# A change to a kernel

A Trainium2 kernel in Tile for eight cores. Each change is traced through the code before it is run; then its result is given, and at the end why.

## The inputs

From the reference program:

~~~python
kernel_name = 'mk_seq_preln_d1_jaxref_r4_bbb792'
~~~

The reference program's inputs, by name, type and shape, before any split over the cores:

~~~text
L0_attn_x: bfloat16 [1, 2048, 512]
L0_attn_ln1_g: bfloat16 [512]
L0_attn_ln1_b: bfloat16 [512]
L0_attn_ln2_g: bfloat16 [512]
L0_attn_ln2_b: bfloat16 [512]
L0_attn_tm_decay: bfloat16 [512]
L0_attn_tm_first: bfloat16 [512]
L0_attn_tm_mk: bfloat16 [1, 1, 512]
L0_attn_tm_mv: bfloat16 [1, 1, 512]
L0_attn_tm_mr: bfloat16 [1, 1, 512]
L0_attn_Wk: bfloat16 [512, 512]
L0_attn_Wv: bfloat16 [512, 512]
L0_attn_Wr: bfloat16 [512, 512]
L0_attn_Wo: bfloat16 [512, 512]
L0_attn_cm_mk: bfloat16 [1, 1, 512]
L0_attn_cm_mr: bfloat16 [1, 1, 512]
L0_attn_Wkey: bfloat16 [2048, 512]
L0_attn_Wval: bfloat16 [512, 2048]
L0_attn_Wcr: bfloat16 [512, 512]
L0_ffn_w_gate_up: bfloat16 [4096, 512]
L0_ffn_w_down: bfloat16 [512, 2048]
~~~

## The kernel

This version passes the check below.

~~~python
import numpy as np
import concourse.bass as bass
from concourse import mybir
from concourse.libnrt import PhysicalAddress, get_dma_mask_from_physical, logical_to_physical_core_id
from concourse.masks import make_identity
DT = mybir.dt.bfloat16
F32 = mybir.dt.float32
ALU = mybir.AluOpType
ACTF = mybir.ActivationFunctionType
EPS = 1e-5
G8 = [list(range(8))]
def input_shard_spec():
    return {}
def core_rank_and_root(arm):
    rank = arm.logical % 8
    root = logical_to_physical_core_id(arm.logical - rank, arm.node_id_4, trn_type="TRN2")
    return rank, PhysicalAddress.from_phys(root), get_dma_mask_from_physical(arm.pa.phys, root)
def kernel(tc, ins, outs):
    nc = tc.nc
    x = ins["L0_attn_x"]
    out = outs[0]
    with (
        tc.sbuf_pool(name="const", bufs=1) as cp,
        tc.sbuf_pool(name="wts", bufs=1) as wp,
        tc.sbuf_pool(name="acts", bufs=1) as ap,
        tc.sbuf_pool(name="work", bufs=2) as kp,
        tc.psum_pool(name="ps", bufs=8) as pp,
    ):
        ident = cp.tile([128, 128], DT, name="ident")
        make_identity(nc, ident[:])
        pid = nc.partition_id()
        def psum(name, shape=(128, 512), dt=F32):
            return pp.tile(list(shape), dt, name=name, tag="ps")
        mask_d = nc.inline_tensor(
            np.concatenate([np.zeros((1, 128)), np.ones((7, 128))]).astype(np.float32), name="mask_c"
        )
        xh = ap.tile([2, 512], DT, name="xh")
        xt = [ap.tile([128, 512], DT, name=f"x{h}") for h in range(2)]
        names = [["ln1_g", "ln1_b", "tm_mr", "tm_mv"], ["ln2_g", "ln2_b", "cm_mk", "cm_mr"]]
        prm = [cp.tile([16, 128], DT, name=f"prm{s}") for s in range(2)]
        def load_params(eng, s):
            for i, n in enumerate(names[s]):
                v = ins["L0_attn_" + n]
                v = v[:] if len(v.shape) == 1 else v[0, 0, :]
                eng.dma_start(out=prm[s][4 * i : 4 * i + 4, :], in_=v.rearrange("(c p) -> c p", p=128))
        nc.scalar.preload_act_table_set("silu_and_others")
        load_params(nc.scalar, 0)
        nc.sync.dma_start(out=xt[0][:], in_=x[0, bass.ds(pid * 256, 128), :])
        nc.sync.dma_start(out=xh[:], in_=x[0, bass.ds(((pid + 7) & 7) * 256 + 254, 2), :])
        nc.sync.dma_start(out=xt[1][:], in_=x[0, bass.ds(pid * 256 + 128, 128), :])
        mask = cp.tile([128, 1], F32, name="mask")
        nc.gpsimd.dma_start(out=mask[:], in_=mask_d[bass.ds(pid, 1), :].rearrange("a p -> p a"))
        load_params(nc.gpsimd, 1)
        nhalf = cp.tile([128, 1], F32, name="nhalf")
        nc.vector.memset(nhalf[:], -0.5)
        avg = cp.tile([128, 128], F32, name="avg")
        nc.vector.memset(avg[:], 1.0 / 512)
        warm = psum("warm")
        def warm_up(n):
            for i in range(n):
                nc.tensor.matmul(warm[:, 0:128], ident[:], ident[:], start=True, stop=True)
        def wt(name, src, rows, cols):
            t = wp.tile([128, cols // 128, rows], DT, name=name)
            nc.sync.dma_start_transpose(out=t[:], in_=src)
            return t
        wr = wt("wr", ins["L0_attn_Wr"][:, :], 512, 512)
        wv = wt("wv", ins["L0_attn_Wv"][:, :], 512, 512)
        wo = wt("wo", ins["L0_attn_Wo"][:, :], 512, 512)
        wkey = [wt(f"wkey{j}", ins["L0_attn_Wkey"][1024 * j : 1024 * j + 1024, :], 1024, 512) for j in range(2)]
        wcr = wt("wcr", ins["L0_attn_Wcr"][:, :], 512, 512)
        wval = [wt(f"wval{j}", ins["L0_attn_Wval"][:, 1024 * j : 1024 * j + 1024], 512, 1024) for j in range(2)]
        wg, wu = [], []
        for j in range(2):
            wg.append(wt(f"wg{j}", ins["L0_ffn_w_gate_up"][1024 * j : 1024 * j + 1024, :], 1024, 512))
            wu.append(wt(f"wu{j}", ins["L0_ffn_w_gate_up"][2048 + 1024 * j : 2048 + 1024 * j + 1024, :], 1024, 512))
        wd = [wt(f"wd{j}", ins["L0_ffn_w_down"][:, 1024 * j : 1024 * j + 1024], 512, 1024) for j in range(2)]
        ET = mybir.EngineType
        with tc.manual_schedule(engines={ET.PE, ET.DVE, ET.Activation, ET.Pool}):
            par, parm, mixb = [None] * 2, [None] * 2, [None] * 2
            def params(s):
                pps = psum("pps", (128, 16), DT)
                nc.tensor.transpose(pps[:], prm[s][:], ident[0:16, 0:16])
                mixb[s] = [None, None]
                return pps
            def keep_params(s, pps):
                par[s] = cp.tile([128, 16], F32, name=f"par{s}")
                nc.scalar.copy(par[s][:], pps[:])
            def mix_weights(s, i):
                mixb[s][i] = cp.tile([128, 4, 129], DT, name=f"mixb{s}{i}")
                nc.scalar.copy(
                    mixb[s][i][:], par[s][:, 8 + 4 * i : 12 + 4 * i].unsqueeze(2).to_broadcast([128, 4, 129])
                )
            def masked_params(s):
                parm[s] = cp.tile([128, 8], F32, name=f"parm{s}")
                nc.vector.tensor_scalar(parm[s][:], par[s][:, 0:8], mask[:], None, ALU.mult)
            def aggregate(st, n, nm):
                mv = kp.tile([128, 2], F32, name=f"mv{nm}")
                nc.vector.bn_aggr(mv[:n], st[:n].rearrange("p a b -> p (a b)"))
                return mv
            def moments(srcs, n, nm):
                st = kp.tile([128, len(srcs), 6], F32, name=f"st{nm}")
                for i, src in enumerate(srcs):
                    nc.vector.bn_stats(st[:n, i, :], src)
                return aggregate(st, n, nm)
            def stats(srcs, n, e, nm):
                return finish_stats(moments(srcs, n, nm), n, e, nm)
            def finish_stats(mv, n, e, nm):
                ve = kp.tile([128, 1], F32, name=f"ve{nm}")
                rs = kp.tile([128, 1], F32, name=f"rs{nm}")
                nc.vector.tensor_scalar(ve[:n], mv[:n, 1:2], e, None, ALU.add)
                nc.gpsimd.tensor_tensor(rs[:n], ve[:n], nhalf[:n], ALU.pow)
                return mv, rs
            def first_scale(mv, n, nm):
                ve = kp.tile([128, 1], F32, name=f"ve{nm}")
                rs = [kp.tile([128, 1], F32, name=f"rs{nm}{i}") for i in range(2)]
                nc.vector.tensor_scalar(ve[:n], mv[:n, 1:2], 1.0 + EPS, EPS * EPS, ALU.mult, ALU.add)
                nc.gpsimd.tensor_tensor(rs[0][:n], ve[:n], nhalf[:n], ALU.pow)
                return rs
            def second_scale(rs, mv, n, nm):
                ve = kp.tile([128, 1], F32, name=f"vf{nm}")
                nc.vector.tensor_scalar(ve[:n], mv[:n, 1:2], 0.25, 0.25 * EPS, ALU.mult, ALU.add)
                nc.gpsimd.tensor_tensor(rs[1][:n], ve[:n], nhalf[:n], ALU.pow)
            def act_moments(src, n, nm):
                junk = kp.tile([128, 512], F32, name=f"jk{nm}")
                tot = kp.tile([128, 1], F32, name=f"tot{nm}")
                neg = kp.tile([128, 1], F32, name=f"neg{nm}")
                ssq = kp.tile([128, 1], F32, name=f"ssq{nm}")
                mv = kp.tile([128, 2], F32, name=f"mv{nm}")
                nc.scalar.activation(junk[:n], src, ACTF.Identity, accum_out=tot[:n])
                nc.vector.tensor_scalar(neg[:n], tot[:n], -1.0 / 512, None, ALU.mult)
                nc.scalar.activation(junk[:n], src, ACTF.Square, bias=neg[:n], accum_out=ssq[:n])
                return tot, ssq, mv
            def act_moments_end(tot, ssq, mv, n):
                nc.vector.tensor_scalar(mv[:n, 1:2], ssq[:n], 1.0 / 512, None, ALU.mult)
                nc.vector.tensor_scalar(mv[:n, 0:1], tot[:n], 1.0 / 512, None, ALU.mult)
            def neg_mean(mv, rs, n, i, nm):
                t = kp.tile([128, 1], F32, name=f"nm{nm}")
                nc.vector.scalar_tensor_tensor(t[:n], mv[:n, 0:1], -1.0, rs[i][:n], ALU.mult, ALU.mult)
                return t
            def affine(dst, src, n, nmr, rs, i):
                nc.scalar.activation(dst, src, ACTF.Identity, bias=nmr[:n], scale=rs[i][:n])
            def normed(src, n, mv, rs, nm):
                z = kp.tile([128, 512], DT, name=f"z{nm}")
                nc.vector.tensor_scalar(z[:n], src, mv[:n, 0:1], rs[:n], ALU.subtract, ALU.mult)
                return z
            def flip(z, n):
                if n < 128:
                    zp = psum("zph", (128, 4, 2), DT)
                    for k in range(4):
                        nc.tensor.transpose(zp[:, k, 0:n], z[0:n, 128 * k : 128 * k + 128], ident[0:n, 0:n])
                    return zp
                zps = [psum("zp", (128, 2, 128), DT) for _ in range(2)]
                for k in range(4):
                    nc.tensor.transpose(zps[k // 2][:, k % 2, :], z[:, 128 * k : 128 * k + 128], ident[:])
                return zps
            def put(dst, c0, zps, s, between=()):
                if s is None:
                    nc.vector.tensor_copy(dst[:, 0:2, c0 : c0 + 128], zps[0][:])
                    nc.scalar.copy(dst[:, 2:4, c0 : c0 + 128], zps[1][:])
                    return
                p = par[s]
                todo = list(between)
                for k in (0, 2, 1, 3):
                    d, zk, g, b = dst[:, k, c0 : c0 + 128], zps[k // 2][:, k % 2, :], p[:, k : k + 1], p[:, 4 + k : 5 + k]
                    if k < 2:
                        nc.vector.tensor_scalar(d, zk, g, b, ALU.mult, ALU.add)
                        if todo:
                            todo.pop(0)()
                    else:
                        nc.scalar.activation(d, zk, ACTF.Identity, bias=b, scale=g)
            def cols(t, s, j, n):
                return t[s][:, 4 * j : 4 * j + 4].unsqueeze(2).to_broadcast([128, 4, n])
            def diff(d, h, c0, n):
                nc.vector.tensor_tensor(d[:, :, c0 : c0 + n], h[:, :, c0 + 1 : c0 + n + 1], h[:, :, c0 : c0 + n], ALU.subtract)
            def mix(dst, h, d, c0, n, mb, between=None):
                t = kp.tile([128, 4, 129], DT, name="mixt")
                nc.vector.tensor_tensor(t[:, :, 0:n], d[:, :, c0 : c0 + n], mb[:, :, 0:n], ALU.mult)
                if between:
                    between()
                nc.vector.tensor_tensor(dst[:, :, c0 : c0 + n], t[:, :, 0:n], h[:, :, c0 : c0 + n], ALU.add)
            hT = ap.tile([128, 4, 258], DT, name="hT")
            dT = ap.tile([128, 4, 257], DT, name="dT")
            mvT = ap.tile([128, 4, 257], DT, name="mvT")
            mrT = ap.tile([128, 4, 257], DT, name="mrT")
            rvT = ap.tile([128, 4, 257], DT, name="rvT")
            x0 = [ap.tile([128, 512], DT, name=f"x0_{h}") for h in range(3)]
            h2T = ap.tile([128, 4, 257], DT, name="h2T")
            d2T = ap.tile([128, 4, 256], DT, name="d2T")
            mkT = ap.tile([128, 4, 256], DT, name="mkT")
            mcT = ap.tile([128, 4, 256], DT, name="mcT")
            x2 = [ap.tile([128, 512], F32, name=f"x2_{h}") for h in range(2)]
            xx2 = [ap.tile([128, 512], F32, name=f"xx2_{h}") for h in range(2)]
            def proj(w, m, c0, n, nm, between=None):
                pss = [psum(nm, (128, 2, 256)) for _ in range(2)]
                for b in range(4):
                    if b == 2 and between:
                        between()
                    for k in range(4):
                        nc.tensor.matmul(
                            pss[b // 2][:, b % 2, 0:n],
                            w[:, k, 128 * b : 128 * b + 128],
                            m[:, k, c0 : c0 + n],
                            start=k == 0,
                            stop=k == 3,
                        )
                return pss
            def gate_r(rps, n, q):
                th = kp.tile([128, 2, 129], DT, name=f"th{q}")
                nc.scalar.activation(th[:, :, 0:n], rps[q][:, :, 0:n], ACTF.Tanh, scale=0.5)
                return [th]
            def gated(ths, vps, c0, n, between=None):
                for q in range(2):
                    if q and between:
                        between()
                    nc.vector.scalar_tensor_tensor(
                        rvT[:, 2 * q : 2 * q + 2, c0 : c0 + n], ths[q][:, :, 0:n], 1.0, vps[q][:, :, 0:n], ALU.add, ALU.mult
                    )
            def out_proj(h):
                c0 = 1 + 128 * h
                ops = [psum("op", (128, 256)) for _ in range(2)]
                for i in range(2):
                    f = slice(256 * i, 256 * i + 256)
                    nc.tensor.matmul(ops[i][:], ident[:], x0[h][:, f], start=True, stop=False)
                    for k in range(4):
                        nc.tensor.matmul(ops[i][:], rvT[:, k, c0 : c0 + 128], wo[:, k, f], start=False, stop=k == 3)
                return ops
            def ln2_moments(h, ops, st, i):
                nc.vector.bn_stats(st[:, i, :], ops[i][:])
                nc.scalar.copy(x2[h][:, 256 * i : 256 * i + 256], ops[i][:])
            warm_up(24)
            m0 = moments([xt[0][:]], 128, "a0")
            r0 = first_scale(m0, 128, "a0")
            toth, ssqh, mh = act_moments(xh[:], 2, "ah")
            keep_params(0, params(0))
            st1 = kp.tile([128, 1, 6], F32, name="sta1")
            nc.vector.bn_stats(st1[:, 0, :], xt[1][:])
            warm_up(14)
            z = normed(xt[0][:], 128, m0, r0[0], "a")
            zps = flip(z, 128)
            act_moments_end(toth, ssqh, mh, 2)
            rh = first_scale(mh, 2, "ah")
            m1 = aggregate(st1, 128, "a1")
            r1 = first_scale(m1, 128, "a1")
            warm_up(12)
            z = kp.tile([128, 512], DT, name="zh")
            def halo_columns():
                nc.vector.tensor_scalar(z[:2], xh[:], mh[:2, 0:1], rh[0][:2], ALU.subtract, ALU.mult)
            th0 = kp.tile([128, 4, 2], F32, name="th0")
            masked_params(0)
            put(hT, 2, zps, 0, [halo_columns])
            zph = flip(z, 2)
            warm_up(20)
            mix_weights(0, 0)
            nc.vector.tensor_tensor(th0[:], zph[:], cols(parm, 0, 0, 2), ALU.mult)
            second_scale(r0, m0, 128, "a0")
            nc.vector.tensor_tensor(hT[:, :, 0:2], th0[:], cols(parm, 0, 1, 2), ALU.add)
            diff(dT, hT, 0, 129)
            second_scale(rh, mh, 2, "ah")
            nm0 = neg_mean(m0, r0, 128, 1, "0")
            mix_weights(0, 1)
            mix(mrT, hT, dT, 0, 129, mixb[0][0])
            affine(x0[0][:], xt[0][:], 128, nm0, r0, 1)
            z = normed(xt[1][:], 128, m1, r1[0], "a")
            box = []
            rps0 = proj(wr, mrT, 0, 129, "rp", lambda: box.append(flip(z, 128)))
            zps = box[0]
            mix(mvT, hT, dT, 0, 129, mixb[0][1])
            nmh = neg_mean(mh, rh, 2, 1, "h")
            second_scale(r1, m1, 128, "a1")
            vps0 = proj(wv, mvT, 0, 129, "vp")
            ths0 = gate_r(rps0, 129, 0)
            put(hT, 130, zps, 0)
            ths0 += gate_r(rps0, 129, 1)
            affine(x0[2][:2], xh[:], 2, nmh, rh, 1)
            pps1 = params(1)
            diff(dT, hT, 129, 128)
            nm1 = neg_mean(m1, r1, 128, 1, "1")
            keep_params(1, pps1)
            affine(x0[1][:], xt[1][:], 128, nm1, r1, 1)
            t1 = kp.tile([128, 4, 129], DT, name="mixt")
            nc.vector.tensor_tensor(t1[:, :, 0:128], dT[:, :, 129:257], mixb[0][0][:, :, 0:128], ALU.mult)
            gated(ths0, vps0, 0, 129)
            nc.vector.tensor_tensor(mrT[:, :, 129:257], t1[:, :, 0:128], hT[:, :, 129:257], ALU.add)
            opA = out_proj(0)
            x0hp = flip(x0[2], 2)
            rps1 = proj(wr, mrT, 129, 128, "rp")
            ohp = psum("ohp", (128, 4))
            for b in range(4):
                for k in range(4):
                    nc.tensor.matmul(
                        ohp[:, b : b + 1], wo[:, k, 128 * b : 128 * b + 128], rvT[:, k, 0:1], start=k == 0, stop=k == 3
                    )
            stA = kp.tile([128, 2, 6], F32, name="stb0")
            mix(mvT, hT, dT, 129, 128, mixb[0][1], lambda: ln2_moments(0, opA, stA, 0))
            ln2_moments(0, opA, stA, 1)
            x0hT = kp.tile([128, 4], F32, name="x0hT")
            nc.vector.tensor_copy(x0hT[:], x0hp[:, :, 1])
            mA, rA = finish_stats(aggregate(stA, 128, "b0"), 128, 4 * EPS, "b0")
            x2h = kp.tile([128, 4], F32, name="x2h")
            sumh = kp.tile([128, 1], F32, name="sumh")
            meanh = psum("meanh", (128, 1))
            varh = psum("varh", (128, 1))
            dh = kp.tile([128, 4], F32, name="dh")
            sqh = kp.tile([128, 4], F32, name="sqh")
            ssh = kp.tile([128, 1], F32, name="ssh")
            zA = normed(x2[0][:], 128, mA, rA, "b")
            nc.vector.scalar_tensor_tensor(x2h[:], ohp[:], 1.0, x0hT[:], ALU.mult, ALU.add, accum_out=sumh[:])
            box = []
            def flip_and_mean():
                box.append(flip(zA, 128))
                nc.tensor.matmul(meanh[:], avg[:], sumh[:], start=True, stop=True)
            vps1 = proj(wv, mvT, 129, 128, "vp", flip_and_mean)
            zps = box[0]
            ths1 = gate_r(rps1, 128, 0) + gate_r(rps1, 128, 1)
            put(h2T, 1, zps, 1)
            nc.vector.tensor_scalar(dh[:], x2h[:], meanh[:], None, ALU.subtract)
            masked_params(1)
            nc.vector.scalar_tensor_tensor(sqh[:], dh[:], 1.0, dh[:], ALU.mult, ALU.mult, accum_out=ssh[:])
            nc.tensor.matmul(varh[:], avg[:], ssh[:], start=True, stop=True)
            mix_weights(1, 0)
            vareh = kp.tile([128, 1], F32, name="vareh")
            rsh = kp.tile([128, 1], F32, name="rsh")
            gated(ths1, vps1, 129, 128, lambda: nc.vector.tensor_scalar(vareh[:], varh[:], 4 * EPS, None, ALU.add))
            nc.gpsimd.tensor_tensor(rsh[:], vareh[:], nhalf[:], ALU.pow)
            opB = out_proj(1)
            nc.vector.scalar_tensor_tensor(sqh[:], dh[:], rsh[:], parm[1][:, 0:4], ALU.mult, ALU.mult)
            nc.vector.tensor_tensor(h2T[:, :, 0], sqh[:], parm[1][:, 4:8], ALU.add)
            diff(d2T, h2T, 0, 128)
            mix(mkT, h2T, d2T, 0, 128, mixb[1][0])
            stB = kp.tile([128, 2, 6], F32, name="stb1")
            for i in range(2):
                ln2_moments(1, opB, stB, i)
            mB, rB = finish_stats(aggregate(stB, 128, "b1"), 128, 4 * EPS, "b1")
            mix_weights(1, 1)
            mix(mcT, h2T, d2T, 0, 128, mixb[1][1])
            zB = normed(x2[1][:], 128, mB, rB, "b")
            kkT = ap.tile([128, 16, 256], DT, name="kkT")
            thc = [ap.tile([128, 512], F32, name=f"thc{h}") for h in range(2)]
            def key(h, j, late=None):
                for q in range(2):
                    kps = psum("kps")
                    for b4 in range(4):
                        b = 4 * q + b4
                        for k in range(4):
                            nc.tensor.matmul(
                                kps[:, 128 * b4 : 128 * b4 + 128],
                                wkey[j][:, k, 128 * b : 128 * b + 128],
                                mkT[:, k, 128 * h : 128 * h + 128],
                                start=k == 0,
                                stop=k == 3,
                            )
                    bb = 8 * j + 4 * q
                    if q and late:
                        late()
                    nc.scalar.activation(
                        kkT[:, bb : bb + 4, 128 * h : 128 * h + 128], kps[:].rearrange("p (b t) -> p b t", b=4), ACTF.Silu
                    )
            def recept(h):
                cps = psum("cps")
                for k in range(4):
                    nc.tensor.matmul(cps[:], mcT[:, k, 128 * h : 128 * h + 128], wcr[:, k, :], start=k == 0, stop=k == 3)
                nc.scalar.activation(thc[h][:], cps[:], ACTF.Tanh, scale=0.5)
            y = [ap.tile([128, 512], F32, name=f"y{h}") for h in range(2)]
            z3T = ap.tile([128, 4, 256], DT, name="z3T")
            def value(h, between=None):
                vps = psum("vps")
                for k in range(16):
                    if k == 13 and between:
                        between()
                    nc.tensor.matmul(
                        vps[:], kkT[:, k, 128 * h : 128 * h + 128], wval[k // 8][:, k % 8, :], start=k == 0, stop=k == 15
                    )
                return vps
            def ln3(h, vps):
                sk = kp.tile([128, 512], F32, name="sk")
                nc.vector.scalar_tensor_tensor(sk[:], thc[h][:], 1.0, vps[:], ALU.add, ALU.mult)
                nc.vector.scalar_tensor_tensor(y[h][:], sk[:], 0.5, xx2[h][:], ALU.mult, ALU.add)
                mv, rs = stats([y[h][:]], 128, EPS, "c%d" % h)
                return normed(y[h][:], 128, mv, rs, "c")
            key(0, 0, lambda: put(h2T, 129, flip(zB, 128), 1))
            diff(d2T, h2T, 128, 128)
            mix(mkT, h2T, d2T, 128, 128, mixb[1][0])
            key(0, 1)
            recept(0)
            mix(mcT, h2T, d2T, 128, 128, mixb[1][1])
            for h in range(2):
                nc.vector.scalar_tensor_tensor(xx2[h][:], x2[h][:], 0.5, xt[h][:], ALU.mult, ALU.add)
            key(1, 0)
            key(1, 1)
            vA = value(0)
            recept(1)
            zA = ln3(0, vA)
            vB = value(1, lambda: put(z3T, 0, flip(zA, 128), None))
            zB = ln3(1, vB)
            aT = ap.tile([128, 16, 256], DT, name="aT")
            def gated_up(h, j):
                for q in range(2):
                    gps = psum("gps")
                    ups = psum("ups")
                    for ps, w in ((gps, wg[j]), (ups, wu[j])):
                        for b4 in range(4):
                            b = 4 * q + b4
                            for k in range(4):
                                nc.tensor.matmul(
                                    ps[:, 128 * b4 : 128 * b4 + 128],
                                    w[:, k, 128 * b : 128 * b + 128],
                                    z3T[:, k, 128 * h : 128 * h + 128],
                                    start=k == 0,
                                    stop=k == 3,
                                )
                    sg = kp.tile([128, 512], DT, name="sg")
                    nc.scalar.activation(sg[:], gps[:], ACTF.Silu)
                    bb = 8 * j + 4 * q
                    nc.vector.tensor_tensor(
                        aT[:, bb : bb + 4, 128 * h : 128 * h + 128],
                        sg[:].rearrange("p (b t) -> p b t", b=4),
                        ups[:].rearrange("p (b t) -> p b t", b=4),
                        ALU.mult,
                    )
            pieces = [(0, 0, 512), (1, 0, 256), (1, 256, 256)]
            ov = out[0, :, :].rearrange("(r h p) f -> h p r f", r=8, h=2)
            every = [ap.tile([128, 8, n], DT, name=f"every{i}") for i, (h, c, n) in enumerate(pieces)]
            def down(h, c, n):
                dps = psum("dps")
                for k in range(16):
                    nc.tensor.matmul(
                        dps[:, 0:n],
                        aT[:, k, 128 * h : 128 * h + 128],
                        wd[k // 8][:, k % 8, c : c + n],
                        start=k == 0,
                        stop=k == 15,
                    )
                res = ap.tile([128, n], DT, name=f"res{h}{c}")
                nc.vector.tensor_tensor(res[:], dps[:, 0:n], y[h][:, c : c + n], ALU.add)
                return res
            gated_up(0, 0)
            zps = flip(zB, 128)
            put(z3T, 128, zps, None)
            gated_up(0, 1)
            gated_up(1, 0)
            res = [down(*pieces[0])]
            gated_up(1, 1)
            res += [down(*p) for p in pieces[1:]]
            with tc.collective(replica_groups=G8, shared_outs=[e[:] for e in every], sems=len(every)) as cc:
                for arm in tc.SwitchCoreId([ET.Pool, ET.SP]):
                    rank, root, engines = core_rank_and_root(arm)
                    for i, r in enumerate(res):
                        cc.remote_dma(
                            every[i][:, rank, :],
                            r[:],
                            remote_sem=cc.sems[i],
                            pid=root.pnc,
                            routing_id=root.rid,
                            dma_engine_mask=engines,
                        )
                    if rank == 0:
                        for i, (h, c, n) in enumerate(pieces):
                            arrivals = 0
                            for q in range(8):
                                src = logical_to_physical_core_id(arm.logical + q, arm.node_id_4, trn_type="TRN2")
                                arrivals += bin(get_dma_mask_from_physical(src, root.phys)).count("1")
                            cc.wait_inc(cc.sems[i], arrivals, acquire=[every[i][:]])
                            nc.sync.dma_start(out=ov[h][:, :, c : c + n], in_=every[i][:])
~~~

## The check

Each version is built for the chip and then run in the instruction-level simulator with its race detector on. The run must end, and the outputs must be finite and agree with the reference within bounds. A version can fail by a data race, a semaphore race, a deadlock, NaN or inf, wrong values, a read of memory that it has not written, or a refusal by the build. The simulator fills memory that was never written with NaN and refuses most reads of bytes that still belong to an earlier tile. Tile gives a tile its slot at its first write; tiles of one tag take their slots in the order in which the code first writes them, while other ready work may be reordered; a deadlock over slots is found when the kernel is built. The race detector takes semaphore waits and drains, with what follows from them, as order. Queue order serves between TensorE's matmuls and transposes, except in the row-tile case below; on another engine it does not order a compute instruction's write after an earlier compute instruction's read, whatever the distance. It also counts as data races, when nothing orders them, two engines on one PSUM bank and 32-partition quadrant, reads included; two matmuls from different row tiles of one tiling mode into one bank and quadrant; and two Pool instructions in which different Q7 cores both read or both write the same 16 partitions, the cores being counted from each operand's start partition. A wait on an engine's compute instruction covers its earlier compute instructions. Most reads of SBUF or PSUM bytes last written under another tensor's name are refused, padding included.

## Change 1, to the kernel above

~~~diff
--- before.py
+++ after.py
@@ -283,19 +283,12 @@
             nc.vector.tensor_tensor(mrT[:, :, 129:257], t1[:, :, 0:128], hT[:, :, 129:257], ALU.add)
             opA = out_proj(0)
             x0hp = flip(x0[2], 2)
-            rps1 = proj(wr, mrT, 129, 128, "rp")
             ohp = psum("ohp", (128, 4))
             for b in range(4):
                 for k in range(4):
                     nc.tensor.matmul(
                         ohp[:, b : b + 1], wo[:, k, 128 * b : 128 * b + 128], rvT[:, k, 0:1], start=k == 0, stop=k == 3
                     )
-            stA = kp.tile([128, 2, 6], F32, name="stb0")
-            mix(mvT, hT, dT, 129, 128, mixb[0][1], lambda: ln2_moments(0, opA, stA, 0))
-            ln2_moments(0, opA, stA, 1)
-            x0hT = kp.tile([128, 4], F32, name="x0hT")
-            nc.vector.tensor_copy(x0hT[:], x0hp[:, :, 1])
-            mA, rA = finish_stats(aggregate(stA, 128, "b0"), 128, 4 * EPS, "b0")
             x2h = kp.tile([128, 4], F32, name="x2h")
             sumh = kp.tile([128, 1], F32, name="sumh")
             meanh = psum("meanh", (128, 1))
@@ -303,35 +296,52 @@
             dh = kp.tile([128, 4], F32, name="dh")
             sqh = kp.tile([128, 4], F32, name="sqh")
             ssh = kp.tile([128, 1], F32, name="ssh")
-            zA = normed(x2[0][:], 128, mA, rA, "b")
+            x0hT = kp.tile([128, 4], F32, name="x0hT")
+            rps1 = proj(
+                wr, mrT, 129, 128, "rp", lambda: nc.tensor.matmul(meanh[:], avg[:], sumh[:], start=True, stop=True)
+            )
+            stA = kp.tile([128, 2, 6], F32, name="stb0")
+            mix(mvT, hT, dT, 129, 128, mixb[0][1], lambda: ln2_moments(0, opA, stA, 0))
+            ln2_moments(0, opA, stA, 1)
+            nc.vector.tensor_copy(x0hT[:], x0hp[:, :, 1])
+            mA = aggregate(stA, 128, "b0")
             nc.vector.scalar_tensor_tensor(x2h[:], ohp[:], 1.0, x0hT[:], ALU.mult, ALU.add, accum_out=sumh[:])
-            box = []
-            def flip_and_mean():
-                box.append(flip(zA, 128))
-                nc.tensor.matmul(meanh[:], avg[:], sumh[:], start=True, stop=True)
-            vps1 = proj(wv, mvT, 129, 128, "vp", flip_and_mean)
-            zps = box[0]
-            ths1 = gate_r(rps1, 128, 0) + gate_r(rps1, 128, 1)
-            put(h2T, 1, zps, 1)
+            mA, rA = finish_stats(mA, 128, 4 * EPS, "b0")
             nc.vector.tensor_scalar(dh[:], x2h[:], meanh[:], None, ALU.subtract)
             masked_params(1)
             nc.vector.scalar_tensor_tensor(sqh[:], dh[:], 1.0, dh[:], ALU.mult, ALU.mult, accum_out=ssh[:])
-            nc.tensor.matmul(varh[:], avg[:], ssh[:], start=True, stop=True)
+            zA = normed(x2[0][:], 128, mA, rA, "b")
+            box = []
+            def flip_and_var():
+                nc.tensor.matmul(varh[:], avg[:], ssh[:], start=True, stop=True)
+                box.append(flip(zA, 128))
+            ths1 = gate_r(rps1, 128, 0) + gate_r(rps1, 128, 1)
             mix_weights(1, 0)
+            vps1 = proj(wv, mvT, 129, 128, "vp", flip_and_var)
+            zps = box[0]
             vareh = kp.tile([128, 1], F32, name="vareh")
             rsh = kp.tile([128, 1], F32, name="rsh")
-            gated(ths1, vps1, 129, 128, lambda: nc.vector.tensor_scalar(vareh[:], varh[:], 4 * EPS, None, ALU.add))
+            nc.vector.tensor_scalar(vareh[:], varh[:], 4 * EPS, None, ALU.add)
             nc.gpsimd.tensor_tensor(rsh[:], vareh[:], nhalf[:], ALU.pow)
+            put(h2T, 1, zps, 1)
+            gated(
+                ths1,
+                vps1,
+                129,
+                128,
+                lambda: nc.vector.scalar_tensor_tensor(
+                    sqh[:], dh[:], rsh[:], parm[1][:, 0:4], ALU.mult, ALU.mult
+                ),
+            )
             opB = out_proj(1)
-            nc.vector.scalar_tensor_tensor(sqh[:], dh[:], rsh[:], parm[1][:, 0:4], ALU.mult, ALU.mult)
             nc.vector.tensor_tensor(h2T[:, :, 0], sqh[:], parm[1][:, 4:8], ALU.add)
+            mix_weights(1, 1)
             diff(d2T, h2T, 0, 128)
             mix(mkT, h2T, d2T, 0, 128, mixb[1][0])
             stB = kp.tile([128, 2, 6], F32, name="stb1")
             for i in range(2):
                 ln2_moments(1, opB, stB, i)
             mB, rB = finish_stats(aggregate(stB, 128, "b1"), 128, 4 * EPS, "b1")
-            mix_weights(1, 1)
             mix(mcT, h2T, d2T, 0, 128, mixb[1][1])
             zB = normed(x2[1][:], 128, mB, rB, "b")
             kkT = ap.tile([128, 16, 256], DT, name="kkT")
~~~

### Trace

1. The diff, in order.
 - Hunk 1a moves `rps1 = proj(wr, mrT, 129, 128, "rp")` from before the `ohp` loop to after it. It also takes out `stA`, the mix, `ln2_moments`, `x0hT` and the statistics, to come back lower down.
 - Hunk 1b drops the early `zA = normed(...)`. `x0hT` is now created next to `ssh`.
 - Hunk 1c gives `proj(wr, ...)` a `between` lambda: a matmul into `meanh` (tag `ps`) reading `avg` and `sumh`.
 - Hunk 1d places the mix, `ln2_moments`, the `x0hT` copy, `aggregate` and the `x2h`/`sumh` instruction after that `proj`.
 - Hunk 1e runs `finish_stats`, `dh`, `masked_params(1)`, `sqh`/`ssh`, then `zA`; `flip_and_var` puts the `varh` matmul and the flip inside `proj(wv, ...)`.
 - Hunk 1f moves `gate_r` and `mix_weights(1, 0)` ahead of that `proj`. `vareh` and `rsh` come before `put`, and the `sqh` scaling goes inside `gated`.
 - Hunk 1g moves `mix_weights(1, 1)` ahead of `diff`.

2. The order of `ohp` and `rps1`. `ohp` reads `rvT[:, k, 0:1]`, written by `gated(ths0, vps0, 0, 129)` earlier in the text, and `wo`, loaded at the start. `rps1` reads `mrT[:, :, 129:257]`, written just before `out_proj(0)`. Both inputs have earlier writers, so swapping these two PE groups is sound. The accumulation groups in `ohp` run one column at a time, each finished before the next starts.

3. The `between` lambda of `rps1`. In `proj` the loop is `for b in range(4)` with `if b == 2 and between: between()`. Trips b=0 and b=1 issue eight matmuls into `pss[0]`. At b=2 the lambda runs on the spot, inside the call, and emits `nc.tensor.matmul(meanh[:], avg[:], sumh[:], start=True, stop=True)`. Trips b=2 and b=3 then fill `pss[1]`. Nothing in `proj` stores the callable for later.
 Question: who has written `sumh` by then? The tile is made by `sumh = kp.tile([128, 1], F32, name="sumh")`, which writes nothing. Its only writer is `nc.vector.scalar_tensor_tensor(x2h[:], ohp[:], 1.0, x0hT[:], ALU.mult, ALU.add, accum_out=sumh[:])`. In the new text that line stands after the whole `proj(wr, ...)` call, after the mix, both `ln2_moments`, the `x0hT` copy and `aggregate`. In the old text it stood before `vps1 = proj(wv, mvT, 129, 128, "vp", flip_and_mean)`, where the `meanh` matmul was emitted.
 So the matmul is recorded as a read with no earlier write of `sumh`. Dependencies follow the recorded order, so there is no read-after-write edge for it to wait on; the later write only gains a write-after-read edge against this matmul.

4. Could another write under the name supply those bytes? `avg` is memset at the start, so that operand is good. A search for `sumh` finds the tile call, the matmul and the one `accum_out`. There is no memset and no earlier generation under that name. A slot comes with the first write, and at the matmul there has been none. The read therefore meets a tile without written bytes, on every core and every schedule: the later write has a write-after-read edge against this matmul.

5. What follows from the value. `meanh` feeds `dh`, then `ssh`, `varh`, `rsh` and column 0 of `h2T`. Unwritten memory holds NaN, so the damage would spread to the outputs, but the read itself comes first.

6. PSUM slots, eight under tag `ps`. First writes run: two `op`, the `zph` for `x0hp`, `ohp`, `rp`, `meanh`, `rp`, then `vp`, `varh`, two `zp`, `vp`. The first eight fill the ring as far as the first `vp`. `varh` can have the slot of the first `op`, released by bn_stats and the copy in `ln2_moments`. The two `zp` can have those of the second `op` and `x0hp`, both read earlier on DVE. The last `vp` can have that of `ohp`, read by the `x2h` instruction. None of those readers depends on `vps1`, so no slot cycle shows here.

7. The second lambda. `flip_and_var` reads `ssh` and `zA`. `ssh` is written by the `sqh` instruction and `zA` by `normed`, both above `proj(wv, ...)`. `varh` is then written before `vareh` reads it. This callback has its producers in front of it, unlike the first.

8. The remaining moves. `gated` calls its `between` at q=1, where `sqh` is rewritten from `dh`, `rsh` and `parm[1]`; `rsh` comes from the Pool `pow` above, and `parm[1]` from `masked_params(1)`. The `h2T[:, :, 0]` write follows. `mix_weights(1, 1)` reads `par[1]`, kept earlier, and precedes `mix(mcT, ...)`. The `vareh` instruction has one PSUM input, and the `x2h` instruction has `ohp` in PSUM and `x0hT` in SBUF. The Trainium skill's PSUM page permits one tensor input from PSUM for a VectorE instruction, so these are legal.

9. Weighing. The only fault found is the `meanh` matmul reading `sumh` ahead of its sole writer, and it is certain. It should be met as a read of memory never written. A refusal already at the build, because the tile has no slot, is the less likely form, and NaN further on comes after the read. The forecast is failure by an unwritten read.

Verdict before the run: it reads memory that it has not written, or goes out of bounds (chance of passing: 3 in 100).

### Result

The version read memory that it had not written, or went out of bounds.

~~~text
concourse.bass_interp.WorkerFailure: Worker process crashed during simulation: 1 (exit code 1), 2 (exit code 1), 3 (exit code 1), 4 (exit code 1), 5 (exit code 1), 6 (exit code 1), 7 (exit code 1), 8 (exit code 1)
Worker 1 raised RuntimeError: Attempt to read data for sbuf tensor sumh_448 (id: 84) accessed memory that's uninitialized
(The other workers' errors are in this exception's `raised`, and on stderr.)
~~~

## Trying a fix

Steps 3 and 4 found this fault: `sumh_448` (id 84), uninitialized on worker 1, is the operand of the `meanh` matmul. A repair must put the `accum_out` writer before the `proj(wr, ...)` call, with the `x0hT` copy it needs; this keeps the mean inside that projection.

~~~diff
--- before.py
+++ after.py
@@ -298,4 +298,6 @@
             ssh = kp.tile([128, 1], F32, name="ssh")
             x0hT = kp.tile([128, 4], F32, name="x0hT")
+            nc.vector.tensor_copy(x0hT[:], x0hp[:, :, 1])
+            nc.vector.scalar_tensor_tensor(x2h[:], ohp[:], 1.0, x0hT[:], ALU.mult, ALU.add, accum_out=sumh[:])
             rps1 = proj(
                 wr, mrT, 129, 128, "rp", lambda: nc.tensor.matmul(meanh[:], avg[:], sumh[:], start=True, stop=True)
@@ -304,7 +306,5 @@
             mix(mvT, hT, dT, 129, 128, mixb[0][1], lambda: ln2_moments(0, opA, stA, 0))
             ln2_moments(0, opA, stA, 1)
-            nc.vector.tensor_copy(x0hT[:], x0hp[:, :, 1])
             mA = aggregate(stA, 128, "b0")
-            nc.vector.scalar_tensor_tensor(x2h[:], ohp[:], 1.0, x0hT[:], ALU.mult, ALU.add, accum_out=sumh[:])
             mA, rA = finish_stats(mA, 128, 4 * EPS, "b0")
             nc.vector.tensor_scalar(dh[:], x2h[:], meanh[:], None, ALU.subtract)
~~~

The copy and the `x2h` instruction need only `x0hp` and `ohp`, both complete in the text above, so `sumh` is written before the matmul is recorded. The PSUM first-write order stays the same; at most seven of the eight slots are live in the projection, and the two early reads release `x0hp` and `ohp` sooner. No cycle appears between PE and DVE. A fault in the later reordering, hidden until now, is the remaining risk. Chance of passing: 93 in 100.

The patched version passed the check.

The run confirms that the patch cures the fault; it was not run on a chip. The matmul stays inside the `wr` projection. The patch gives up the change's placing of the copy and the `x2h` instruction after `aggregate`: in VectorE's order the mix into `mvT` now stands behind the reads of `x0hp` and `ohp`. Moving the `meanh` matmul alone below the old `x2h` line is another place, untested, so the "must" of the try is too strong. No hunk is proven alone.

## Why change 1 failed

The deciding rule comes from the code and the stated check: a callback emits its instructions where the call runs, and a matmul's operand must be written before the matmul reads it. Before the change, `flip_and_mean` was passed to the `wv` projection, whose call stood below the `x2h` line.

A chip would be harmed too (not run): the matmul would take whatever bytes lay there, and by the code they reach column 0 of `h2T`.

The trace in hindsight. The forecast of an unwritten read was right. Step 3 decided it, and step 4 closed the way out by searching for another writer. The result also settles the doubt in step 9: the build let the read through and the simulator refused it. Step 6 recounts correctly: its first eight writes hold for the failing order and for the patched version. It leaves out that the second `op`, like the first, is also read by the ScalarE copy in `ln2_moments`; that copy does not depend on `vps1` either. Step 2 is right that `ohp` and `rps1` may swap, and the patched version keeps `ohp` first. Step 7's callback, with its producers above it, is unchanged in the patched version, which passed.

To carry over. When a change moves an instruction into a callback of a helper that emits instructions as it is called, find the first write of each operand it reads and check that it is emitted before that instruction is, at the point where the helper runs the callback, not just before the result's first use.
